# A change to a kernel

A Trainium2 kernel in raw Bass. Each change is traced through the code before it is run; then its result is given, and at the end why.

## The inputs

The reference program's inputs, by name, type and shape:

~~~text
x: float32 [8, 512, 256]
ctx_1024: float32 [8, 64, 256]
condB_tau: float32 [8]
fside_BxS2_0: float32 [8, 64]
condB_pt: float32 [8]
_lenS2: int32 [8]
L0_xcond_Wq: float32 [256, 256]
L0_xcond_bq: float32 [256]
L0_xcond_Wk: float32 [256, 256]
L0_xcond_bk: float32 [256]
L0_xcond_Wv: float32 [256, 256]
L0_xcond_bv: float32 [256]
L0_xcond_Wo: float32 [256, 256]
L0_xcond_bo: float32 [256]
L0_ffn_gate_w: float32 [256, 8]
L0_ffn_w1: float32 [8, 256, 512]
L0_ffn_b1: float32 [8, 512]
L0_ffn_ln1_g: float32 [8, 512]
L0_ffn_ln1_b: float32 [8, 512]
L0_ffn_w2: float32 [8, 512, 256]
L0_ffn_b2: float32 [8, 256]
L0_ffn_ln_g: float32 [256]
L0_ffn_ln_b: float32 [256]
L1_xcond_Wq: float32 [256, 256]
L1_xcond_bq: float32 [256]
L1_xcond_Wk: float32 [256, 256]
L1_xcond_bk: float32 [256]
L1_xcond_Wv: float32 [256, 256]
L1_xcond_bv: float32 [256]
L1_xcond_Wo: float32 [256, 256]
L1_xcond_bo: float32 [256]
L1_ffn_W1: float32 [256, 1024]
L1_ffn_b1: float32 [1024]
L1_ffn_quantum_phases: float32 [1024]
L1_ffn_quantum_weights_real: float32 [1024]
L1_ffn_quantum_weights_imag: float32 [1024]
L1_ffn_W2: float32 [1024, 256]
L1_ffn_b2: float32 [256]
L2_xcond_W_a: float32 [256, 256]
L2_xcond_W_c: float32 [256, 512]
L2_ffn_router_w: float32 [8, 256]
L2_ffn_w1: float32 [8, 1024, 256]
L2_ffn_b1: float32 [8, 1024]
L2_ffn_w2: float32 [8, 256, 1024]
L2_ffn_b2: float32 [8, 256]
L3_xcond_Wq: float32 [256, 256]
L3_xcond_bq: float32 [256]
L3_xcond_Wk: float32 [256, 256]
L3_xcond_bk: float32 [256]
L3_xcond_Wv: float32 [256, 256]
L3_xcond_bv: float32 [256]
L3_xcond_Wo: float32 [256, 256]
L3_xcond_bo: float32 [256]
L3_ffn_w_gate: float32 [1024, 256]
L3_ffn_w_up: float32 [1024, 256]
L3_ffn_w_down: float32 [256, 1024]
~~~

## The kernel

This version passes the check below. Parts that the changes do not touch are left out, as marked.

~~~python
from contextlib import ExitStack
import numpy as np
import concourse.bass as bass
from concourse import mybir
F32 = mybir.dt.float32
BF16 = mybir.dt.bfloat16
I32 = mybir.dt.int32
U32 = mybir.dt.uint32
ALU = mybir.AluOpType
ACT = mybir.ActivationFunctionType
AX = mybir.AxisListType
P = 128
NB, SEQ, D = 8, 512, 256
TPB = SEQ // P
NT = NB * TPB
DC = D // P
S = 64
# ... lines 18 to 24 left out
E, TOPK = 8, 2
F0, F1, F2, F3 = 512, 1024, 1024, 1024
NTILES = TOPK * NT + E - 1
EPS = 1e-5
MAGIC = 1.5 * 2.0 ** 23
TWO_PI = 2.0 * np.pi
WINDOW, DEV_POW = 16.0, 128.0
C_ID, C_TRI, C_ONE = 0, P, 2 * P
# ... lines 33 to 35 left out
C_P = C_L + S
C_E = C_P + 1
C_J = C_E + E
C_PART = C_J + NTILES
# ... lines 40 to 46 stand in the diff
    c[:, C_ID:C_ID + P] = np.eye(P)
    c[:, C_TRI:C_TRI + P] = p[:, None] < p[None, :]
    c[:, C_ONE:C_ONE + P] = 1.0
# ... lines 50 to 53 left out
    c[:, C_E:C_E + E] = E - np.arange(E)
    c[:, C_J:C_J + NTILES] = np.arange(NTILES)
    c[:, C_PART] = p
# ... lines 57 to 62 stand in the diff
        eng.wait_ge(sem, value)
def over_batches(eng, step, count=NB):
    step(0, 0, True, False)
    with eng.Fori(0, (count - 2) // 2) as i:
        step(i * 2 + 1, 1, False, False)
        step(i * 2 + 2, 0, False, False)
    step(count - 1, 1, False, True)
# ... lines 70 to 78 left out
class Core:
    def __init__(self, nc, ctx, a):
        self.nc, self.a = nc, a
        self.stale = []
        sem = lambda n: ctx.enter_context(nc.semaphore(n))
        self.zeroed, self.const_in = sem("zeroed"), sem("const_in")
# ... lines 85 to 88 left out
        sb = lambda n, s, d=F32: ctx.enter_context(nc.sbuf_tensor(n, s, d))
        self.x = sb("x_res", [P, NT * D])
        self.cst = sb("cst", [P, C_N])
# ... lines 92 to 102 left out
        self.x_in, self.small_in = [sem(f"x_in{b}") for b in range(NB)], sem("small_in")
        self.zs = nc.dram_tensor("rows_in", [(1 + NT) * P, D], F32, kind="Internal").ap()
# ... lines 105 to 111 stand in the diff
        self.arriving, self.loading = None, True
        self.f1_in, self.win_in, self.f3_in = sem("f1_in"), sem("win_in"), sem("f3_in")
# ... lines 114 to 119 stand in the diff
    ctx = ExitStack()
    sb = lambda n, s, d=F32: ctx.enter_context(nc.sbuf_tensor(n, s, d))
    def ps(name, shape, dtype=F32):
        size = int(np.prod(shape[1:]))
        words = size // (2 if dtype == BF16 else 1)
        at, taken[0] = taken[0], taken[0] + -(-words // BANK)
        assert taken[0] <= 8, name
        ap = k.psum[:, at * BANK:at * BANK + words]
        if dtype == BF16:
            ap = ap.bitcast(BF16)
        return ap if len(shape) == 2 else ap.rearrange("p (a b) -> p a b", a=shape[1])
    def sem(name):
        handle = ctx.enter_context(nc.semaphore(name))
        k.stale.append(handle)
        return handle
    return ctx, sb, ps, sem
# ... lines 136 to 147 left out
def load_stage(nc, k):
    ctx, sb, ps, sem = scoped(k)
    a = k.a
    with ctx:
        zero_set, ones_set = sem("ld_zero_set"), sem("ld_ones")
        with nc.Block() as block:
# ... lines 154 to 158 left out
            def _(act):
                act.dma_start(k.cst[:, :], a["cst"]).then_inc(k.small_in, 16)
# ... lines 161 to 174 left out
class Norm:
    def __init__(self, k, sem, name, shift=None):
        self.k, self.shift = k, shift
# ... lines 178 to 180 left out
    def statistics(self, dve, n, at=None):
        at = self.k.xt(n) if at is None else at
# ... lines 183 to 191 left out
    def root(self, pool, b):
        k, tiles = self.k, bass.ds(b * TPB, TPB)
# ... lines 194 to 203 left out
class LoopNorm(Norm):
    def moments(self, dve, b):
        k, ch = self.k, self.chain
        tiles = bass.ds(b * TPB, TPB)
# ... lines 208 to 221 left out
        k, tiles = self.k, bass.ds(b * TPB, TPB)
# ... lines 223 to 251 left out
        act.activation(got, got, ACT.Copy, scale=k.wt[0][:, n:n + 1]).then_inc(self.scaled, 1)
# ... lines 253 to 269 left out
def load_attention(eng, k, L, names="qkvo"):
    for c in names:
        eng.dma_start(k.att_w[c][:, :, :], k.a[f"L{L}_xcond_W{c}"]).then_inc(k.att_in, 16)
    for c in names:
        t, src = k.att_b["qkvo".index(c)], k.a[f"L{L}_xcond_b{c}"]
        eng.dma_start(t[:, :], src if c in "qk" else src.partition_broadcast(P)).then_inc(k.att_in, 16)
def attention(nc, k, L):
    ctx, sb, ps, sem = scoped(k)
    a = k.a
    nm = f"a{L}_"
    W = DC * GW
    SLOTS = HPC // 2
    with ctx:
# ... lines 283 to 286 left out
        shift = sb(nm + "shift", [P, NT])
        zT = sb(nm + "zT", [P, DC, SEQ])
# ... lines 289 to 292 left out
        of = sb(nm + "of", [P, 2, DK])
# ... lines 294 to 308 left out
        z_done, xb_done = sem(nm + "z_done"), sem(nm + "xb_done")
# ... lines 310 to 317 left out
        normed = NormedArrival(k, sb, sem, nm + "ar_", shift) if k.arriving == 0 else None
        k.arriving = None
        coming = arrival or normed
        in_norm = coming.norm if coming else Norm(k, sem, nm + "in", shift) if loading else None
        centred = in_norm.centred if in_norm else sem(nm + "centred")
        router = RouterFront(k, sb, sem, nm + "r_", L, 2) if L == 0 else None
        late_ps, late_copied = sem(nm + "late_ps"), sem(nm + "late_copied")
        out_norm = Norm(k, sem, nm + "out", k.shift if router else None)
# ... lines 326 to 329 left out
        if loading:
            rest = sb(nm + "rest", [P, NB * S])
# ... lines 332 to 334 left out
        with nc.Block() as block:
# ... lines 336 to 354 left out
            def _(pool):
# ... lines 356 to 359 left out
                for j in range(2):
                    pool.memset(of[j * S:(j + 1) * S, j, :], 1.0).then_inc(va_init, 1)
# ... lines 362 to 367 stand in the diff
                    pool.tensor_tensor(xs, xs, bo[:, None, :].to_broadcast([P, TPB, D]), ALU.add).then_inc(xb_done, 1)
# ... lines 369 to 386 left out
                for b in range(NB):
# ... lines 388 to 401 left out
                            normed.gain(pool, b + 3)
                    if in_norm and b + 2 < NB:
# ... lines 404 to 409 stand in the diff
                        for t in range(2, TPB):
                            arrival.add_first(pool, (b + 3) * TPB + t)
                    if not coming and b + 1 < NB:
                        add_bias(b + 1)
                    if router:
                        if b == 0:
                            pool.wait_ge(router.post_in, 16)
                        if b > 2:
                            router.add_post(pool, b - 3)
# ... lines 419 to 424 left out
            def _(pe):
                def turn(b, c):
                    if c == 0:
                        pe.wait_ge(z_done, b + 1)
# ... lines 429 to 470 left out
                def values(b, s, u):
# ... lines 472 to 474 left out
                    for c in range(DC):
                        for bank, own in ((val_b, True), (sum_b, False)):
                            for i in range(SLOTS):
                                slot = i // 2 * SLOTS + c * 2 + i % 2
# ... lines 479 to 666 left out
            def _(dve):
# ... lines 668 to 720 left out
                    def then(n, op):
                        op.then_inc(split, 1)
                        dve.wait_ge(split, n)
# ... lines 724 to 735 left out
                def step(b, s):
                    more = b + 1 < NB
                    for t in range(TPB):
# ... lines 739 to 760 left out
                        if normed:
                            if t == (0 if b else 1) and b + 3 < NB:
                                normed.sum_statistics(dve, b + 3)
                            if t == 2 and b + 2 < NB:
# ... lines 765 to 770 stand in the diff
                            for i in (0, 1):
# ... lines 772 to 831 left out
                if router:
                    take_logits(AHEAD - 1)
def dispatch(nc, k, L):
    ctx, sb, ps, sem = scoped(k)
    nm = f"r{L}_"
# ... lines 837 to 845 stand in the diff
            words = -(-width // (2 if dtype == BF16 else 1))
            at, taken[0] = taken[0], taken[0] + words
            assert taken[0] <= 3 * DC * SEQ
            part = work[:, at:at + words]
# ... lines 850 to 861 stand in the diff
        top = [sb(f"{nm}top{j}", [P, NT]) for j in range(TOPK)]
        gap, den = sb(nm + "gap", [P, NT]), sb(nm + "den", [P, NT])
        rank, turn_of, tile_of = (sb(nm + n, [P, TOPK * NT]) for n in ("rank", "turn", "tile"))
        cnt = [sb(f"{nm}cnt{j}", [P, E]) for j in range(3)]
# ... lines 866 to 915 stand in the diff
                    pe.wait_ge(lo_done, c + 1)
                    pe.wait_ge(slot_done, c + 1)
                    for i in range(NJ):
                        mm = pe.matmul(idb[:, 0:2 * NTILES], at_slot[s][:, i, :],
# ... lines 920 to 925 stand in the diff
                    act.wait_ge(zT_ps, t + 1)
                    act.activation(zT[:, :, t * P:(t + 1) * P], bank[t][:, 0:D].rearrange("p (c q) -> p c q", c=DC),
                                   ACT.Copy).then_inc(zT_copied, 1)
                for t in range(TPB):
                    n = EARLY + t
                    act.activation(z[:, t * D:(t + 1) * D], k.xt(n), ACT.Identity, bias=k.shift[:, n:n + 1],
                                   scale=k.rstd[:, n:n + 1]).then_inc(z_done, 1)
# ... lines 933 to 959 stand in the diff
                count = [0]
                def then(op):
# ... lines 962 to 969 stand in the diff
                        then(dve.tensor_reduce(largest, src, AX.X, ALU.max))
                        then(dve.tensor_tensor(found, src, bc(largest[:, :, None]), ALU.is_equal))
                        then(dve.tensor_tensor(found, found, bc(k.cst[:, None, C_E:C_E + E]), ALU.mult))
                        then(dve.tensor_reduce(code[:, tiles], found, AX.X, ALU.max))
# ... lines 974 to 1000 stand in the diff
                then(dve.tensor_scalar(den[:, :], k.wt[1][:, :], 1.0, None, ALU.add))
                then(dve.reciprocal(k.wt[0][:, :], den[:, :]))
                then(dve.tensor_tensor(k.wt[1][:, :], k.wt[1][:, :], k.wt[0][:, :], ALU.mult))
                dve.wait_ge(place_ps, 1)
# ... lines 1005 to 1011 stand in the diff
                then(dve.tensor_scalar(turn_of[:, :], turn_of[:, :], MAGIC, None, ALU.add))
                then(dve.tensor_scalar(turn_of[:, :], turn_of[:, :], MAGIC, None, ALU.subtract))
                then(dve.scalar_tensor_tensor(slot16[:, :], turn_of[:, :], -float(P), rank[:, :], ALU.mult, ALU.add))
                then(dve.tensor_scalar(tiles[:, :], tiles[:, :], P - 1.0, 1.0 / P, ALU.add, ALU.mult))
                then(dve.tensor_scalar(tiles[:, :], tiles[:, :], -(0.5 - 0.5 / P), MAGIC, ALU.add, ALU.add))
                then(dve.tensor_scalar(tiles[:, :], tiles[:, :], MAGIC, None, ALU.subtract))
                src = tiles
                for sh, dst in ((1, cnt[1]), (2, cnt[2]), (4, cnt[1])):
                    dve.tensor_copy(dst[:, 0:sh], src[:, 0:sh]).then_inc(v, 1)
                    count[0] += 1
                    then(dve.tensor_tensor(dst[:, sh:E], src[:, sh:E], src[:, 0:E - sh], ALU.add))
                    src = dst
                end, start = cnt[1], cnt[2]
                then(dve.tensor_tensor(start[:, :], end[:, :], tiles[:, :], ALU.subtract))
                then(dve.tensor_tensor(each(prod), each(hot), start[:, None, :].to_broadcast([P, TOPK * NT, E]), ALU.mult))
                then(dve.tensor_reduce(tile_of[:, :], each(prod), AX.X, ALU.add))
                then(dve.tensor_tensor(tile16[:, :], tile_of[:, :], turn_of[:, :], ALU.add))
                for c in range(CHUNKS):
                    s, own = c % 2, slice(c * NJ, (c + 1) * NJ)
                    wait_pos(dve, ids_ps, c - 1)
                    dve.tensor_tensor(at_tile[s][:, :, :], tiles16[:, None, :].to_broadcast([P, NJ, NTILES]),
# ... lines 1033 to 1043 stand in the diff
                then(dve.tensor_scalar(over[:, :], row[:, :], float(P + NT * P), -float(NT * P), ALU.is_ge, ALU.mult))
                then(dve.tensor_tensor(k.src[:, :], row[:, :], over[:, :], ALU.add))
# ... lines 1046 to 1052 stand in the diff
    step(1, 1, True, lambda d: True)
    with eng.Fori(1, loop) as i:
        step(i * 2, 0, False, lambda d: True)
        step(i * 2 + 1, 1, False, lambda d: True)
    for j in range(2 * loop, NTILES):
        step(j, j % 2, False, lambda d, j=j: j + d < NTILES)
# ... lines 1059 to 1066 left out
def experts(nc, k, L):
    ctx, sb, ps, sem = scoped(k)
    a = k.a
    nm = f"e{L}_"
# ... lines 1071 to 1074 left out
    with ctx:
# ... lines 1076 to 1092 left out
        y_b = ps(nm + "py", [P, 512])
        x_in, y_out = k.row_in, k.row_out
        past = [16 * k.mixtures * ((NTILES + 1 - s) // 2) for s in range(2)]
# ... lines 1096 to 1236 left out
def experts_gelu(nc, k):
    ctx, sb, ps, sem = scoped(k)
    a = k.a
    nm = "e2_"
    F, FC = F2, F2 // P
    N1 = DC * F
    with ctx:
# ... lines 1244 to 1253 left out
        past = [16 * k.mixtures * ((NTILES + 1 - s) // 2) for s in range(2)]
        xT_ps, xT_copied, w_copied, h_ps, gelu_done, y_ps, y_done = (
            sem(nm + c) for c in ("xT_ps", "xT_copied", "w_copied", "h_ps", "gelu_done", "y_ps", "y_done"))
        owner = lambda eng, j: eng.value_load(k.owner[0:1, bass.ds(j, 1)], min_val=0, max_val=E - 1)
        with nc.Block() as block:
# ... lines 1259 to 1323 left out
            def _(dve):
# ... lines 1325 to 1329 left out
                def step(j, s, first, more):
# ... lines 1331 to 1334 left out
                    if not first:
                        wait_pos(dve, y_out[s], j * 8 + (past[s] - (8 if s else 0)))
# ... lines 1337 to 1343 left out
            def _(pool):
                for j in range(3):
                    fetch_rows(pool, k, j, xin, xT_ps)
                for j in range(NTILES):
                    if j + 3 < NTILES:
# ... lines 1349 to 1366 stand in the diff
        sp.wait_ge(self.z_done, TPB * (r + 1))
        sp.dma_start(self.k.zs[P + r * SEQ:P + (r + 1) * SEQ, :].rearrange("(t p) d -> p t d", p=P),
                     self.z[r % 2][:, :, :]).then_inc(self.stored[r % 2], 16)
    def all_stored(self, sp):
        for s in range(2):
            sp.wait_ge(self.stored[s], 16 * ((AHEAD + 1 - s) // 2))
    def normalise(self, act, m, centred):
        k, r, t = self.k, m // TPB, m % TPB
        if t == 0:
            act.wait_ge(centred, r + 1)
            if r > 1:
                act.wait_ge(self.copied, TPB * (r - 1))
                act.wait_ge(self.stored[r % 2], 16 * (r // 2))
        act.activation(self.z[r % 2][:, t, :], k.xt(m), ACT.Identity, bias=k.shift[:, m:m + 1],
                       scale=k.rstd[:, m:m + 1]).then_inc(self.z_done, 1)
    def turn(self, pe, m, dst):
        pe.wait_ge(self.z_done, m + 1)
        for c in range(DC):
            mm = pe.transpose(dst[:, c * P:(c + 1) * P], self.z[m // TPB % 2][:, m % TPB, c * P:(c + 1) * P], self.k.ident)
        return mm
    def logits(self, pe, r, dst, copied=None):
        pe.wait_ge(self.gate_in, 16)
# ... lines 1389 to 1408 stand in the diff
        self.k = k
# ... lines 1410 to 1420 stand in the diff
        eng.wait_ge(self.rows_in[b % R], 48 * (b // R) + 48)
    def fetch(self, sp, b):
        wait_pos(sp, self.x_done, b - R + 1)
        at = P + b * SEQ
        src = self.k.zs[at:at + SEQ, :].rearrange("(t p) d -> p t d", p=P)
        sp.dma_start(self.u[b % R], src).then_inc(self.rows_in[b % R], 16)
        for j in range(TOPK):
# ... lines 1428 to 1433 stand in the diff
            for t in range(TPB):
                n, at = b * TPB + t, self.u[b % R][:, t, :]
# ... lines 1436 to 1438 left out
                dve.scalar_tensor_tensor(at, self.y[j][b % R][:, t, :], self.k.wt[j][:, n:n + 1], at,
                                         ALU.mult, ALU.add).then_inc(done, 1)
    def scale(self, act, j, b):
        self.landed(act, b)
        for t in range(TPB):
            n, at = b * TPB + t, self.y[j][b % R][:, t, :]
            o = act.activation(at, at, ACT.Copy, scale=self.k.wt[j][:, n:n + 1])
        o.then_inc(self.scaled, 1)
    def sum(self, pool, b):
        u = self.u[b % R]
        for j, done in enumerate((self.part, self.summed)):
# ... lines 1450 to 1452 left out
            pool.tensor_tensor(u, u, self.y[j][b % R], ALU.add).then_inc(done, TPB)
# ... lines 1454 to 1458 left out
    def normalise_sum(self, act, b):
        act.wait_ge(self.u_norm.centred, b + 1)
        for t in range(TPB):
            n, at = b * TPB + t, self.u[b % R][:, t, :]
            o = act.activation(at, at, ACT.Identity, bias=self.u_shift[:, n:n + 1], scale=self.k.rstd[:, n:n + 1])
        o.then_inc(self.u_done, 1)
    def gain(self, eng, b):
        u = self.u[b % R]
# ... lines 1467 to 1473 stand in the diff
    def statistics(self, dve, b):
        dve.wait_ge(self.x_done, b + 1)
# ... lines 1476 to 1478 left out
def expert_rows(k, j, b):
    at = P + (j * NT + b * TPB) * P
    return k.ys[at:at + SEQ, :].rearrange("(t p) d -> p t d", p=P)
def load_expert_constants(eng, k, L):
    for t, (name, spread) in zip(k.expert_constants, (("b2", True), ("bt", False), ("b1", True), ("gt", False)
                                                      )[:4 if L == 0 else 2]):
        src = k.a[f"L{L}_ffn_{name}"]
        eng.dma_start(t[:, :], src.partition_broadcast(P) if spread else src).then_inc(k.const_in, 16)
        k.consts += 16
def mixture(nc, k, L):
    ctx, sb, ps, sem = scoped(k)
# ... lines 1490 to 1492 left out
        k.owner = sb(f"x{L}_owner", [1, NTILES], I32)
# ... lines 1494 to 1502 left out
def load_quantum(eng, k):
    for t, src in zip(k.f1, ("L1_ffn_W1", "L1_ffn_W2", "L1_ffn_par")):
        eng.dma_start(t[:, :, :], k.a[src]).then_inc(k.f1_in, 16)
    eng.dma_start(k.f1[3][:, :], k.a["L1_ffn_b2"].partition_broadcast(P)).then_inc(k.f1_in, 16)
def load_window(eng, k):
    wa, wc, pt, ln = k.win
    for t, src in ((wa, "L2_Wa"), (wc, "L2_Wc")):
        eng.dma_start(t[:, :, :], k.a[src]).then_inc(k.win_in, 16)
    for t, src in ((pt, "pt"), (ln, "len")):
        eng.dma_start(t[:, :], k.a[src].partition_broadcast(P)).then_inc(k.win_in, 16)
# ... lines 1513 to 1515 left out
def quantum_ffn(nc, k):
    ctx, sb, ps, sem = scoped(k)
    nm = "f1_"
# ... lines 1519 to 1521 left out
    with ctx:
# ... lines 1523 to 1525 left out
        zT = [sb(f"{nm}zT{s}", [P, DC, SEQ]) for s in range(2)]
# ... lines 1527 to 1534 left out
        z_done, b_done, zT_ps, zT_copied, h_ps, u_done, near_done, frac, sine, mixed, q_done, y_ps, x_added = (
            sem(nm + n) for n in ("z", "b", "zT_ps", "zT_copied", "h_ps", "u", "near", "frac", "sine",
                                  "mixed", "q", "y_ps", "x"))
        with nc.Block() as block:
# ... lines 1539 to 1542 left out
            def _(pool):
                pool.wait_ge(w_in, 64)
                def bias(b):
                    pool.wait_ge(z_done, b + 1)
                    xs = k.x[:, bass.ds(b * (TPB * D), TPB * D)].rearrange("p (t d) -> p t d", t=TPB)
# ... lines 1548 to 1569 left out
                def then(op):
                    n[0] += 1
                    op.then_inc(v, 1)
                    dve.wait_ge(v, n[0])
# ... lines 1574 to 1728 left out
def window_attention(nc, k):
    ctx, sb, ps, sem = scoped(k)
    nm = "a2_"
    a = k.a
    with ctx:
        wa, wc, pt, ln = k.win
        lo, hi, lf = sb(nm + "lo", [P, NB]), sb(nm + "hi", [P, NB]), sb(nm + "lf", [P, NB])
# ... lines 1736 to 1739 left out
        zT = [sb(f"{nm}zT{s}", [P, DC, SEQ]) for s in range(2)]
# ... lines 1741 to 1750 left out
        router, r_ps = RouterFront(k, sb, sem, nm + "r_", 2, 1), sem(nm + "r_ps")
# ... lines 1752 to 1759 left out
        with nc.Block() as block:
# ... lines 1761 to 1777 left out
            def _(dve):
                n = [0]
                def then(op):
                    n[0] += 1
                    op.then_inc(v, 1)
                    dve.wait_ge(v, n[0])
# ... lines 1784 to 1808 left out
                def softmax(b, s, between):
                    p = pr[s][:, :, :]
                    at = lambda t: t[:, bass.ds(b, 1), :].to_broadcast([P, TPB, S])
# ... lines 1812 to 1816 left out
                    dve.tensor_tensor(p, p, at(neg), ALU.add).then_inc(s_masked, 1)
                    dve.wait_ge(s_masked, b + 1)
                    dve.tensor_reduce(mx[:, :], p, AX.X, ALU.max).then_inc(s_max, 1)
                    dve.wait_ge(s_max, b + 1)
                    dve.tensor_tensor(p, p, bt(mx), ALU.subtract).then_inc(s_sub, 1)
                    between()
                    dve.wait_ge(e_done, b + 1)
                    dve.tensor_reduce(sm[:, :], p, AX.X, ALU.add).then_inc(s_sum, 1)
# ... lines 1825 to 1828 left out
                def residual(b, s):
                    dve.wait_ge(t_done, (b + 1) * TPB)
                    xs = k.x[:, bass.ds(b * (TPB * D), TPB * D)].rearrange("p (t d) -> p t d", t=TPB)
                    dve.tensor_tensor(xs, th[s][:, :, :], xs, ALU.add).then_inc(x_added, 1)
# ... lines 1833 to 1837 left out
                def step(b, s, after):
# ... lines 1839 to 1841 left out
                    if after(2):
# ... lines 1843 to 1848 stand in the diff
                for b in range(NB):
                    step(b, b % 2, lambda d, b=b: b + d < NB)
                residual(NB - 1, 1)
# ... lines 1852 to 1857 stand in the diff
            def _(act):
                act.wait_ge(v, 2)
                act.activation(gauss[:, :], dist[:, :], ACT.Exp, scale=-1.0 / DEV_POW).then_inc(ga, 1)
                def copy(b, s):
                    act.wait_ge(zT_ps, b + 1)
                    wait_pos(act, y_ps, (b - 1) * TPB)
                    act.activation(zT[s][:, :, :], bank[:, :, :], ACT.Copy).then_inc(zT_copied, 1)
                def take_rows(r, half, rb=rb):
                    act.wait_ge(r_ps, 2 * r + half + 1)
                    to = router.zT[0][:, :, half * 2 * P:(half + 1) * 2 * P].rearrange("p c (t q) -> p t c q", t=2)
                    act.activation(to, rb[:, :].rearrange("p (t c q) -> p t c q", t=2, c=DC),
                                   ACT.Copy).then_inc(router.copied, 2)
                def take_logits(r):
                    act.wait_ge(router.lg_ps, r + 1)
                    act.activation(router.taken(r), tb[:, D:LG], ACT.Copy).then_inc(router.lg_read, 1)
                def step(b, s, after):
# ... lines 1874 to 1880 left out
                    act.activation(pT[:, :], tb[:, 0:TPB // 2 * P], ACT.Copy).then_inc(t_copied, 1)
# ... lines 1882 to 1989 left out
        self.z_done, self.z_max, self.z_clip, self.z_scale, self.z_round = (
            sem(nm + n) for n in ("z_head", "z_max", "z_clip", "z_scale", "z_round"))
# ... lines 1992 to 2043 left out
def ternary_ffn(nc, k, out):
    ctx, sb, ps, sem = scoped(k)
    nm = "f3_"
    a = k.a
    FC = F3 // P
    with ctx:
# ... lines 2050 to 2065 left out
        z_done, z_max, z_clip, z_scale, z_gain, z_round, x_ps, x_copied = (
            sem(nm + n) for n in ("z", "z_max", "z_clip", "z_scale", "z_gain", "z_round", "x_ps", "x_copied"))
# ... lines 2068 to 2070 left out
        stored = sem(nm + "stored")
# ... lines 2072 to 2074 left out
        with nc.Block() as block:
# ... lines 2076 to 2185 left out
            def _(pe):
# ... lines 2187 to 2216 left out
                def step(b, s, after):
                    for t in range(TPB):
                        m = b * TPB + t
                        ahead = (m + 2, t + 2, s) if t < TPB - 2 else (m + 2, t + 2 - TPB, 1 - s)
# ... lines 2221 to 2242 left out
            def _(sp):
                def step(b, s, first, last):
                    sp.wait_ge(x_added, b * TPB + TPB)
                    xs = k.x[:, bass.ds(b * (TPB * D), TPB * D)].rearrange("p (t d) -> p t d", t=TPB)
# ... lines 2247 to 2254 left out
def store_stage(nc, k, out):
    ctx, sb, ps, sem = scoped(k)
    with ctx:
        stored = sem("stored")
        with nc.Block() as block:
            @block.sync
            def _(sp):
                for b in range(NB):
                    sp.dma_start(out[b].rearrange("(t p) d -> p t d", p=P),
                                 k.x[:, b * TPB * D:(b + 1) * TPB * D].rearrange("p (t d) -> p t d", t=TPB)
                                 ).then_inc(stored, 16)
                sp.wait_ge(stored, 16 * NB)
def build(nc, a, out, stages="a0 m0 a1 f1 w2 m2 a3 f3"):
    nothing = lambda sp: None
    with ExitStack() as ctx:
# ... lines 2270 to 2275 left out
        room = lambda n, words: weights.enter_context(nc.sbuf_tensor(n, [P, words], F32))
        def run(st, ahead=nothing):
# ... lines 2278 to 2295 left out
        def first_stage(st):
            return todo[0] == st
# ... lines 2298 to 2304 stand in the diff
        if "m0" in todo:
            run("m0")
            weights.close()
        if "m2" in todo:
            before = k.w_count if "m0" in todo else 0
# ... lines 2310 to 2316 stand in the diff
                    sb("f1_b2", [P, D]))
            k.win = (sb("a2_wa", [P, DC, D]), sb("a2_wc", [P, 2 * DC, D]), sb("a2_pt", [P, NB]),
# ... lines 2319 to 2358 left out
    for L in (0, 1, 3):
# ... lines 2360 to 2366 left out
    for L, w1, w2 in ((0, i["L0_ffn_w1"], i["L0_ffn_w2"]),
                      (2, i["L2_ffn_w1"].transpose(0, 2, 1), i["L2_ffn_w2"].transpose(0, 2, 1))):
# ... lines 2369 to 2397 left out
~~~

## The check

Each version is built for the chip and then run in the instruction-level simulator with its race detector on. The run must end, and the outputs must be finite and agree with the reference within bounds. A version can fail by a data race, a semaphore race, a deadlock, NaN or inf, wrong values, a read of memory that it has not written, or a refusal by the build. The simulator fills memory that was never written with NaN and refuses most reads of bytes that still belong to an earlier tile. The race detector takes semaphore waits and drains, with what follows from them, as order. Queue order serves between TensorE's matmuls and transposes, except in the row-tile case below; on another engine it does not order a compute instruction's write after an earlier compute instruction's read, whatever the distance. It also counts as data races, when nothing orders them, two engines on one PSUM bank and 32-partition quadrant, reads included; two matmuls from different row tiles of one tiling mode into one bank and quadrant; and two Pool instructions in which different Q7 cores both read or both write the same 16 partitions, the cores being counted from each operand's start partition. A wait on an engine's compute instruction covers its earlier compute instructions. Most reads of SBUF or PSUM bytes last written under another tensor's name are refused, padding included.

## Change 1, to the kernel above

~~~diff
--- before.py
+++ after.py
@@ -40,7 +40,11 @@
 C_HI = C_PART + 1
 C_I = C_HI + TOPK * NT
 C_SPARE = C_I + P
-C_N = C_SPARE + NTILES
+C_MINE = C_SPARE + NTILES
+C_WHEN = C_MINE + 1
+C_N = C_WHEN + 2
+GQ = P // TPB
+ROUTE = NB * P + NT * E + E + DC * GQ
 def constants():
     c = np.zeros((P, C_N), np.float32)
     p = np.arange(P)
@@ -57,6 +61,9 @@
     c[:, C_HI:C_HI + TOPK * NT] = 1 + np.arange(TOPK * NT)
     c[:, C_I:C_I + P] = p
     c[:, C_SPARE:C_SPARE + NTILES] = P * (1 + TOPK * NT + np.arange(NTILES)) + p[:, None]
+    c[:, C_MINE] = E - p % E
+    for i in range(2):
+        c[:, C_WHEN + i] = i * (NT // 2) + p // E
     return c
 def wait_pos(eng, sem, value):
     if not (isinstance(value, int) and value <= 0):
@@ -105,7 +112,7 @@
         self.ys = nc.dram_tensor("rows_out", [(1 + TOPK * NT + NTILES) * P, D], F32, kind="Internal").ap()
         self.src, self.dst = (sb(n, [P, NTILES], U32) for n in ("src", "dst"))
         self.wt = [sb(f"wt{j}", [P, NT]) for j in range(TOPK)]
-        self.gate, self.shift = sb("gate", [P, DC, E]), sb("shift", [P, NT])
+        self.shift = sb("shift", [P, NT])
         self.att_w = {c: sb("att_w" + c, [P, DC, D]) for c in "qkvo"}
         self.att_b = [sb("att_b" + c, [P, DC if c in "qk" else D]) for c in "qkvo"]
         self.att_in, self.att_loads = sem("att_in"), 0
@@ -114,6 +121,14 @@
         self.ident = self.cst[:, C_ID:C_ID + P]
     def xt(self, n):
         return self.x[:, bass.ds(n * D, D)]
+    def set_route(self, room):
+        at = NB * P
+        self.lgT = room[:, 0:at].rearrange("p (b q) -> p b q", b=NB)
+        both = room[:, at:at + NT * E + E].bitcast(BF16)
+        self.earlier = [both[:, i * (NT * E + E):i * (NT * E + E) + NT * E] for i in range(2)]
+        self.same = [both[:, i * (NT * E + E) + NT * E:(i + 1) * (NT * E + E)] for i in range(2)]
+        at += NT * E + E
+        self.gate = room[:, at:at + DC * GQ].rearrange("p (c e) -> p c e", c=DC)
 BANK = 512
 def scoped(k):
     nc, taken = k.nc, [0]
@@ -362,6 +377,8 @@
                 pool.wait_ge(va_init, 2)
                 if ternary:
                     ternary.constants(pool)
+                if router:
+                    router.clear_gate(pool)
                 def add_bias(b):
                     pool.wait_ge(z_done, b + 1)
                     xs = k.x[:, b * (TPB * D):(b + 1) * (TPB * D)].rearrange("p (t d) -> p t d", t=TPB)
@@ -404,6 +421,8 @@
                         in_norm.root(pool, b + 2)
                     if normed and b + 3 < NB:
                         normed.add_sum(pool, b + 3)
+                    if normed and b == 2:
+                        normed.add_post(pool)
                     if b >= lag:
                         out_norm.root(pool, b - lag)
                     if arrival and b + 3 < NB:
@@ -765,6 +784,8 @@
                                 normed.statistics(dve, b + 2)
                         if loading and b + 2 < NB and t == 1:
                             statistics(b + 2)
+                        if router and n == 2:
+                            router.order(dve)
                         if t == 3 - lag and b >= lag:
                             out_norm.moments(dve, b - lag)
                         if ternary and t == 1:
@@ -837,9 +858,6 @@
     NJ = TOPK * NT // CHUNKS
     EARLY = AHEAD * TPB
     with ctx:
-        gate = k.gate
-        if L == 0:
-            post_b, post_in = sb(nm + "post_b", [P, D]), sem(nm + "post_in")
         work = sb(nm + "work", [P, 4 * DC * SEQ])
         taken = [0]
         def late(width, dtype=F32):
@@ -850,12 +868,11 @@
             return part.bitcast(BF16) if dtype == BF16 else part
         z = work[:, 3 * DC * SEQ:4 * DC * SEQ]
         zT = work[:, 0:DC * SEQ].rearrange("p (c q) -> p c q", c=DC)
-        lgt = k.lgt.rearrange("p (t e) -> p t e", t=NT)
         eq, rest = (sb(nm + n, [P, NT, E]) for n in ("eq", "rest"))
         chosen = k.zero[:, :].rearrange("p (t e) -> p t e", t=NT)
         old = {c: k.att_w[c][:, :, :].rearrange("p c d -> p (c d)") for c in "qkvo"}
         hot, prod = (old[c].rearrange("p (j t e) -> p j t e", j=TOPK, t=NT) for c in "vo")
-        ahead, total = [prod[:, 0, :, :], rest], eq
+        counts = sb(nm + "counts", [P, 2, P], BF16)
         code = sb(nm + "code", [P, NT])
         slots16, tiles16 = sb(nm + "slots16", [P, P], BF16), sb(nm + "tiles16", [P, NTILES], BF16)
         slot16, tile16 = (sb(nm + n, [P, TOPK * NT], BF16) for n in ("slot16", "tile16"))
@@ -866,50 +883,58 @@
         at_slot = [old[c].bitcast(BF16).rearrange("p (i q) -> p i q", i=NJ) for c in "qk"]
         at_tile = [late(NJ * NTILES, BF16).rearrange("p (i t) -> p i t", i=NJ) for s in range(2)]
         names = [late(NJ * 2 * NTILES, BF16).rearrange("p (i a t) -> p i a t", i=NJ, a=2) for s in range(2)]
-        ended = late(NTILES * E).rearrange("p (t e) -> p t e", t=NTILES)[0:1, :, :]
-        last = late(NTILES)[0:1, :]
+        past, whose, mine = late(E), late(1), late(NTILES)
         ids = late(2 * NTILES).rearrange("p (a t) -> p a t", a=2)
         row, over = late(NTILES), late(NTILES)
         bank, lg = [ps(f"{nm}bank{t}", [P, 512]) for t in range(TPB)], ps(nm + "lg", [P, 512])
-        pp, idb = ps(nm + "pp", [P, 512]), ps(nm + "ids", [P, 512])
-        (stored, z_done, zT_ps, zT_copied, lg_ps, lg_read, selected, v, chosen_done, place_ps, gap_done, gap_exp,
-         hot_done, slot_done, hi_done, lo_done, ids_ps) = (
-            sem(nm + c) for c in ("stored", "z_done", "zT_ps", "zT_copied", "lg_ps", "lg_read", "selected", "v",
-                                  "chosen", "place_ps", "gap", "gap_exp", "hot", "slot", "hi", "lo", "ids_ps"))
+        early = ps(nm + "early", [P, 2 * 512])
+        pp, idb = (early[:, i * 512:(i + 1) * 512] for i in range(2))
+        told = ps(nm + "told", [P, 512])
+        by_tile = lambda t: t.rearrange("p (t x) -> p t x", x=GQ)[:, :, 0:E]
+        (stored, z_done, zT_ps, zT_copied, early_ps, lgT_ps, lgT_copied, lg_ps, selected, v, chosen_done, count_ps,
+         count_copied, place_ps, gap_done, gap_exp, hot_done, slot_done, hi_done, lo_done, ids_ps, owned, owner_ps) = (
+            sem(nm + c) for c in ("stored", "z_done", "zT_ps", "zT_copied", "early_ps", "lgT_ps", "lgT_copied", "lg_ps",
+                                  "selected", "v", "chosen", "count_ps", "counts", "place_ps", "gap", "gap_exp", "hot",
+                                  "slot", "hi", "lo", "ids_ps", "owned", "owner_ps"))
         with nc.Block() as block:
             @block.sync
             def _(sp):
-                if L == 0:
-                    sp.dma_start(post_b[:, :], k.a["L0_ffn_ln_b"].partition_broadcast(P)).then_inc(post_in, 16)
                 for b in range(NB):
                     k.late(sp, b)
                 sp.wait_ge(z_done, TPB)
                 sp.dma_start(k.zs[P + AHEAD * SEQ:P + NB * SEQ, :].rearrange("(t p) d -> p t d", p=P),
                              z.rearrange("p (t d) -> p t d", t=TPB)).then_inc(stored, 16)
-                sp.wait_ge(selected, 2)
+                sp.wait_ge(place_ps, 1)
                 load_expert_constants(sp, k, L)
                 sp.wait_ge(stored, 16)
                 sp.wait_ge(k.zeroed, 16)
             @block.tensor
             def _(pe):
                 flat = lambda t: t.rearrange("p t e -> p (t e)")
+                for b in range(AHEAD):
+                    mm = pe.transpose(early[:, b * P:(b + 1) * P], k.lgT[:, b, :], k.ident)
+                mm.then_inc(early_ps, 1)
                 for t in range(TPB):
                     pe.wait_ge(z_done, t + 1)
                     for c in range(DC):
                         mm = pe.transpose(bank[t][:, c * P:(c + 1) * P], z[:, t * D + c * P:t * D + (c + 1) * P], k.ident)
                     mm.then_inc(zT_ps, 1)
-                for t in range(TPB):
-                    pe.wait_ge(zT_copied, t + 1)
-                    for c in range(DC):
-                        mm = pe.matmul(lg[:, t * E:(t + 1) * E], zT[:, c, t * P:(t + 1) * P], gate[:, c, :],
-                                       start=(c == 0), stop=(c == DC - 1))
-                mm.then_inc(lg_ps, 1)
+                pe.wait_ge(zT_copied, TPB)
+                gate_products(pe, k, zT, lg[:, 0:P]).then_inc(lgT_ps, 1)
+                pe.wait_ge(lgT_copied, 1)
+                pe.transpose(lg[:, P:2 * P], k.lgT[:, AHEAD, :], k.ident).then_inc(lg_ps, 1)
                 pe.wait_ge(chosen_done, 1)
+                for i in range(2):
+                    mm = pe.matmul(told[:, i:i + 1], flat(chosen)[:, i * P:(i + 1) * P], k.cst[:, C_ONE:C_ONE + 1],
+                                   start=True, stop=True)
+                mm.then_inc(count_ps, 1)
                 pe.matmul(pp[:, 0:NT * E], k.cst[:, C_TRI:C_TRI + P], flat(chosen), start=True, stop=False)
-                pe.wait_ge(chosen_done, 2)
-                pe.matmul(pp[:, 0:NT * E], k.cst[:, C_ONE:C_ONE + P], flat(total[:, :, :]), start=False, stop=True)
-                pe.matmul(pp[:, NT * E:NT * E + E], k.cst[:, C_ONE:C_ONE + P], ahead[STEPS % 2][:, NT - 1, :],
-                          start=True, stop=True).then_inc(place_ps, 1)
+                pe.wait_ge(count_copied, 1)
+                for i in range(2):
+                    pe.matmul(told[:, E:2 * E], counts[:, i, :], k.same[i], start=(i == 0), stop=(i == 1))
+                for i in range(2):
+                    mm = pe.matmul(pp[:, 0:NT * E], counts[:, i, :], k.earlier[i], start=False, stop=(i == 1))
+                mm.then_inc(place_ps, 1)
                 for c in range(CHUNKS):
                     s = c % 2
                     pe.wait_ge(hi_done, c + 1)
@@ -920,6 +945,9 @@
                                        names[s][:, i, :, :].rearrange("p a t -> p (a t)"),
                                        start=(c == 0 and i == 0), stop=(c == CHUNKS - 1 and i == NJ - 1))
                     mm.then_inc(ids_ps, 1)
+                pe.wait_ge(owned, 1)
+                pe.matmul(told[:, P:P + NTILES], k.cst[:, C_ONE:C_ONE + P], mine[:, :],
+                          start=True, stop=True).then_inc(owner_ps, 1)
             @block.scalar
             def _(act):
                 def copy(t):
@@ -933,27 +961,27 @@
                     if t > 0:
                         copy(t - 1)
                 copy(TPB - 1)
+                act.wait_ge(lgT_ps, 1)
+                act.activation(k.lgT[:, AHEAD, :], lg[:, 0:P], ACT.Copy).then_inc(lgT_copied, 1)
+                act.wait_ge(count_ps, 1)
+                act.activation(counts[:, :, :], told[:, 0:2, None].to_broadcast([P, 2, P]),
+                               ACT.Copy).then_inc(count_copied, 1)
                 act.wait_ge(gap_done, 1)
                 act.activation(k.wt[1][:, :], gap[:, :], ACT.Exp).then_inc(gap_exp, 1)
                 for c in range(CHUNKS):
                     s = c % 2
                     act.wait_ge(hot_done, c + 1)
-                    for i in range(NJ // 2):
+                    for i in range(HI_ACT):
                         act.activation(names[s][:, i, 0, :], at_tile[s][:, i, :], ACT.Copy, scale=1.0 + c * NJ + i)
                     act.activation(names[s][:, :, 1, :], at_tile[s][:, :, :], ACT.Copy,
                                    scale=k.cst[:, C_PART:C_PART + 1]).then_inc(lo_done, 1)
             @block.gpsimd
             def _(pool):
-                if L == 0:
-                    pool.wait_ge(post_in, 16)
-                    pool.wait_ge(z_done, TPB)
-                    xs = k.x[:, AHEAD * (TPB * D):NB * (TPB * D)].rearrange("p (t d) -> p t d", t=TPB)
-                    pool.tensor_tensor(xs, xs, post_b[:, None, :].to_broadcast([P, TPB, D]), ALU.add)
                 for c in range(CHUNKS):
                     s = c % 2
                     pool.wait_ge(hot_done, c + 1)
-                    hi = k.cst[:, C_HI + c * NJ + NJ // 2:C_HI + (c + 1) * NJ, None].to_broadcast([P, NJ // 2, NTILES])
-                    pool.tensor_tensor(names[s][:, NJ // 2:, 0, :], at_tile[s][:, NJ // 2:, :], hi,
+                    hi = k.cst[:, C_HI + c * NJ + HI_ACT:C_HI + (c + 1) * NJ, None].to_broadcast([P, NJ - HI_ACT, NTILES])
+                    pool.tensor_tensor(names[s][:, HI_ACT:, 0, :], at_tile[s][:, HI_ACT:, :], hi,
                                        ALU.mult).then_inc(hi_done, 1)
             @block.vector
             def _(dve):
@@ -962,8 +990,7 @@
                     count[0] += 1
                     op.then_inc(v, 1)
                     dve.wait_ge(v, count[0])
-                def select(tiles):
-                    src = lgt[:, tiles, :]
+                def select(tiles, src):
                     bc = lambda t: t.to_broadcast([P, tiles.stop - tiles.start, E])
                     for j in range(TOPK):
                         largest, mine, found = top[j][:, tiles], hot[:, j, tiles, :], eq[:, tiles, :]
@@ -974,27 +1001,15 @@
                         then(dve.tensor_tensor(mine, found, bc(code[:, tiles, None]), ALU.is_equal))
                         if j == 0:
                             then(dve.scalar_tensor_tensor(rest[:, tiles, :], mine, -3e38, src, ALU.mult, ALU.add))
-                            dve.sem_inc(selected, 1)
                             src = rest[:, tiles, :]
                 then(dve.tensor_copy(slots16[:, :], k.cst[:, C_I:C_I + P]))
                 then(dve.tensor_copy(tiles16[:, :], k.cst[:, C_J:C_J + NTILES]))
-                select(slice(0, EARLY))
+                dve.wait_ge(early_ps, 1)
+                select(slice(0, EARLY), by_tile(early[:, 0:AHEAD * P]))
                 dve.wait_ge(lg_ps, 1)
-                dve.tensor_copy(lgt[:, EARLY:NT, :], lg[:, 0:TPB * E].rearrange("p (t e) -> p t e", t=TPB)
-                                ).then_inc(lg_read, 1)
-                dve.wait_ge(lg_read, 1)
-                select(slice(EARLY, NT))
+                select(slice(EARLY, NT), by_tile(lg[:, P:2 * P]))
                 dve.wait_ge(k.zeroed, 16)
                 then(dve.tensor_tensor(chosen[:, :, :], hot[:, 0, :, :], hot[:, 1, :, :], ALU.add))
-                dve.sem_inc(chosen_done, 1)
-                src = chosen
-                for i in range(STEPS):
-                    sh, dst = 1 << i, ahead[(i + 1) % 2]
-                    dve.tensor_copy(dst[:, 0:sh, :], src[:, 0:sh, :]).then_inc(v, 1)
-                    count[0] += 1
-                    then(dve.tensor_tensor(dst[:, sh:NT, :], src[:, sh:NT, :], src[:, 0:NT - sh, :], ALU.add))
-                    src = dst
-                then(dve.tensor_tensor(total[:, :, :], src[:, :, :], chosen[:, :, :], ALU.subtract))
                 dve.sem_inc(chosen_done, 1)
                 dve.tensor_tensor(gap[:, :], top[1][:, :], top[0][:, :], ALU.subtract).then_inc(gap_done, 1)
                 dve.wait_ge(gap_exp, 1)
@@ -1005,7 +1020,7 @@
                 both = lambda t: t[:, :, :, :].rearrange("p j t e -> p j (t e)")
                 each = lambda t: t[:, :, :, :].rearrange("p j t e -> p (j t) e")
                 tiles = cnt[0]
-                then(dve.tensor_copy(tiles[:, :], pp[:, NT * E:NT * E + E]))
+                then(dve.tensor_copy(tiles[:, :], told[:, E:2 * E]))
                 then(dve.tensor_tensor(both(prod), both(hot), pp[:, None, 0:NT * E].to_broadcast([P, TOPK, NT * E]), ALU.mult))
                 then(dve.tensor_reduce(rank[:, :], each(prod), AX.X, ALU.add))
                 then(dve.tensor_scalar(turn_of[:, :], rank[:, :], 1.0 / P, -(0.5 - 0.5 / P), ALU.mult, ALU.add))
@@ -1033,11 +1048,10 @@
                                       tile16[:, own, None].to_broadcast([P, NJ, NTILES]), ALU.is_equal).then_inc(hot_done, 1)
                     dve.tensor_tensor(at_slot[s][:, :, :], slots16[:, None, :].to_broadcast([P, NJ, P]),
                                       slot16[:, own, None].to_broadcast([P, NJ, P]), ALU.is_equal).then_inc(slot_done, 1)
-                wide = lambda t: t.to_broadcast([1, NTILES, E])
-                then(dve.tensor_tensor(ended[:, :, :], wide(k.cst[0:1, C_J:C_J + NTILES, None]), wide(end[0:1, None, :]),
-                                       ALU.is_ge))
-                then(dve.tensor_reduce(last[:, :], ended[:, :, :], AX.X, ALU.add))
-                then(dve.tensor_scalar(k.owner[:, :], last[:, :], E - 1.0, None, ALU.min))
+                then(dve.tensor_scalar(past[:, :], end[:, :], k.cst[:, C_PART:C_PART + 1], None, ALU.is_le))
+                then(dve.tensor_reduce(whose[:, :], past[:, :], AX.X, ALU.add))
+                then(dve.tensor_scalar(mine[:, :], k.ident[:, 0:NTILES], whose[:, :], None, ALU.mult))
+                dve.sem_inc(owned, 1)
                 dve.wait_ge(ids_ps, CHUNKS)
                 then(dve.tensor_copy(ids[:, :, :], idb[:, 0:2 * NTILES].rearrange("p (a t) -> p a t", a=2)))
                 then(dve.scalar_tensor_tensor(row[:, :], ids[:, 0, :], float(P), ids[:, 1, :], ALU.mult, ALU.add))
@@ -1046,7 +1060,9 @@
                 then(dve.scalar_tensor_tensor(over[:, :], row[:, :], float(P), k.cst[:, C_SPARE:C_SPARE + NTILES],
                                               ALU.is_lt, ALU.mult))
                 then(dve.tensor_tensor(k.dst[:, :], row[:, :], over[:, :], ALU.add))
-CHUNKS, STEPS = 8, 5
+                dve.wait_ge(owner_ps, 1)
+                then(dve.tensor_scalar(k.owner[:, :], told[0:1, P:P + NTILES], E - 1.0, None, ALU.min))
+CHUNKS, HI_ACT = 8, 6
 def over_tiles(eng, step, ahead):
     loop = (NTILES - ahead) // 2
     step(0, 0, True, lambda d: True)
@@ -1349,18 +1365,38 @@
                         fetch_rows(pool, k, j + 3, xin, xT_ps)
                     send_rows(pool, k, j, y, y_done)
                 rows_sent(pool, k)
+def gate_products(pe, k, zT, dst):
+    for c in range(DC):
+        for t in range(TPB):
+            mm = pe.matmul(dst[t * GQ:(t + 1) * GQ, :], k.gate[:, c, :], zT[:, c, t * P:(t + 1) * P],
+                           start=(c == 0), stop=(c == DC - 1))
+    return mm
 class RouterFront:
     def __init__(self, k, sb, sem, nm, L, buffers):
         self.k, self.L = k, L
         self.z = [sb(f"{nm}z{s}", [P, TPB, D]) for s in range(2)]
         self.zT = [sb(f"{nm}zT{s}", [P, DC, SEQ]) for s in range(buffers)]
-        self.gate_in, self.z_done, self.copied, self.lg_ps, self.lg_read = (
-            sem(nm + n) for n in ("gate_in", "z_done", "copied", "lg_ps", "lg_read"))
+        self.gate_zero, self.gate_in, self.z_done, self.copied, self.lg_ps, self.lg_read, self.same_done = (
+            sem(nm + n) for n in ("gate_zero", "gate_in", "z_done", "copied", "lg_ps", "lg_read", "same"))
         self.stored = [sem(f"{nm}stored{s}") for s in range(2)]
         if L == 0:
             self.post_b, self.post_in = sb(nm + "post_b", [P, D]), sem(nm + "post_in")
+    def clear_gate(self, pool):
+        pool.memset(self.k.gate[:, :, :], 0.0).then_inc(self.gate_zero, 1)
+    def order(self, dve):
+        k = self.k
+        for i in range(2):
+            dve.tensor_scalar(k.same[i], k.cst[:, C_E:C_E + E], k.cst[:, C_MINE:C_MINE + 1], None,
+                              ALU.is_equal).then_inc(self.same_done, 1)
+        dve.wait_ge(self.same_done, 2)
+        for i in range(2):
+            dve.scalar_tensor_tensor(k.earlier[i].rearrange("p (t e) -> p t e", t=NT),
+                                     k.cst[:, C_J:C_J + NT, None].to_broadcast([P, NT, E]),
+                                     k.cst[:, C_WHEN + i:C_WHEN + i + 1],
+                                     k.same[i][:, None, :].to_broadcast([P, NT, E]), ALU.is_gt, ALU.mult)
     def load(self, sp):
-        sp.dma_start(self.k.gate[:, :, :], self.k.a[f"L{self.L}_gate"]).then_inc(self.gate_in, 16)
+        sp.wait_ge(self.gate_zero, 1)
+        sp.dma_start(self.k.gate[:, :, 0:E], self.k.a[f"L{self.L}_gate"]).then_inc(self.gate_in, 16)
         if self.L == 0:
             sp.dma_start(self.post_b[:, :], self.k.a["L0_ffn_ln_b"].partition_broadcast(P)).then_inc(self.post_in, 16)
     def store(self, sp, r):
@@ -1389,20 +1425,16 @@
         pe.wait_ge(self.copied, TPB * (r + 1) if copied is None else copied)
         wait_pos(pe, self.lg_read, r)
         zT = self.zT[r % len(self.zT)]
-        for t in range(TPB):
-            for c in range(DC):
-                mm = pe.matmul(dst[:, t * E:(t + 1) * E], zT[:, c, t * P:(t + 1) * P], self.k.gate[:, c, :],
-                               start=(c == 0), stop=(c == DC - 1))
-        mm.then_inc(self.lg_ps, 1)
+        gate_products(pe, self.k, zT, dst).then_inc(self.lg_ps, 1)
     def taken(self, r):
-        return self.k.lgt[:, r * TPB * E:(r + 1) * TPB * E]
+        return self.k.lgT[:, r, :]
     def add_post(self, pool, r):
         k = self.k
         pool.wait_ge(self.z_done, TPB * (r + 1))
         xs = k.x[:, r * (TPB * D):(r + 1) * (TPB * D)].rearrange("p (t d) -> p t d", t=TPB)
         pool.tensor_tensor(xs, xs, self.post_b[:, None, :].to_broadcast([P, TPB, D]), ALU.add)
 AHEAD = NB - 1
-LG = D + TPB * E
+LG = D + P
 R = 3
 class NormedArrival:
     def __init__(self, k, sb, sem, nm, shift):
@@ -1410,11 +1442,12 @@
         part = lambda i: k.w2[:, i * (TPB * D):(i + 1) * (TPB * D)].rearrange("p (t d) -> p t d", t=TPB)
         self.u = [part(r) for r in range(R)]
         self.y = [[part(R + R * j + r) for r in range(R)] for j in range(TOPK)]
-        self.g = sb(nm + "g", [P, D])
+        self.g, self.post_b = sb(nm + "g", [P, D]), sb(nm + "post_b", [P, D])
         self.u_shift = sb(nm + "u_shift", [P, NT])
         self.rows_in = [sem(f"{nm}rows_in{r}") for r in range(R)]
         self.g_in, self.scaled, self.part, self.summed, self.u_done, self.u_scaled, self.x_done = (
             sem(nm + c) for c in ("g_in", "scaled", "part", "summed", "u_done", "u_scaled", "x_done"))
+        self.post_in, self.post_done = sem(nm + "post_in"), sem(nm + "post_done")
         self.u_norm = Norm(k, sem, nm + "u", self.u_shift)
         self.norm = Norm(k, sem, nm + "in", shift)
     def landed(self, eng, b):
@@ -1428,6 +1461,8 @@
             sp.dma_start(self.y[j][b % R], expert_rows(self.k, j, b)).then_inc(self.rows_in[b % R], 16)
         if b == 0:
             sp.dma_start(self.g[:, :], self.k.a["L0_ffn_ln_g"].partition_broadcast(P)).then_inc(self.g_in, 16)
+        if b == R:
+            sp.dma_start(self.post_b[:, :], self.k.a["L0_ffn_ln_b"].partition_broadcast(P)).then_inc(self.post_in, 16)
     def sum_alone(self, dve, b):
         self.landed(dve, b)
         for j in range(TOPK):
@@ -1467,7 +1502,13 @@
         eng.wait_ge(self.g_in, 16)
         eng.wait_ge(self.u_done, b + 1)
         eng.tensor_tensor(u, u, self.g[:, None, :].to_broadcast([P, TPB, D]), ALU.mult).then_inc(self.u_scaled, 1)
+    def add_post(self, pool):
+        xs = self.k.x[:, AHEAD * (TPB * D):NB * (TPB * D)].rearrange("p (t d) -> p t d", t=TPB)
+        pool.wait_ge(self.post_in, 16)
+        pool.tensor_tensor(xs, xs, self.post_b[:, None, :].to_broadcast([P, TPB, D]), ALU.add).then_inc(self.post_done, 1)
     def add_sum(self, eng, b):
+        if b == AHEAD:
+            eng.wait_ge(self.post_done, 1)
         xs = self.k.x[:, b * (TPB * D):(b + 1) * (TPB * D)].rearrange("p (t d) -> p t d", t=TPB)
         eng.wait_ge(self.u_scaled, b + 1)
         eng.tensor_tensor(xs, xs, self.u[b % R], ALU.add).then_inc(self.x_done, 1)
@@ -1843,6 +1884,8 @@
                         normalise(b + 2, s)
                     if not is_first(b):
                         statistics(b - 1)
+                    else:
+                        router.order(dve)
                 normalise(1, 1)
                 dve.wait_ge(ga, 1)
                 prepare(0, 0)
@@ -1852,6 +1895,7 @@
                 statistics(NB - 1)
             @block.gpsimd
             def _(pool):
+                router.clear_gate(pool)
                 for b in range(NB):
                     norm.root(pool, b)
             @block.scalar
@@ -2298,7 +2342,7 @@
         if "m0" in todo:
             k.w1, k.w2 = room("m0_w1", E * DC * F0), room("m0_w2", E * F0 // P * D)
             k.w_count = 16 * 2 * E
-            k.lgt = room("m0_lgt", NT * E)
+            k.set_route(room("m0_route", ROUTE))
             k.late = (lambda eng, b: m0_weights(eng) if b == 0 else None) if first_stage("m0") else lambda eng, b: None
         if "a0" in todo:
             run("a0", m0_weights if "m0" in todo else nothing)
@@ -2310,7 +2354,7 @@
             k.w_count = before + 16 * 2 * E
             k.w2 = room("m2_w2", E * F2 // P * D)
             k.b2_room = room("x2_b2", E * D)
-            k.lgt = k.b2_room[:, 0:NT * E]
+            k.set_route(k.b2_room[:, 0:ROUTE])
         with ExitStack() as small:
             sb = lambda n, s, d=F32: small.enter_context(nc.sbuf_tensor(n, s, d))
             k.f1 = (sb("f1_w1", [P, DC, F1]), sb("f1_w2", [P, F1 // P, D]), sb("f1_par", [P, 4, F1 // P]),
~~~

### Trace

1. Inventory, in diff order.
- Constants: `C_MINE`, `C_WHEN`, `GQ` = 32, `ROUTE`; `constants()` fills three new columns.
- Core: persistent `gate` goes; `set_route` carves `lgT`, `earlier`, `same`, `gate` from a room.
- Attention: `clear_gate`, `normed.add_post` at b == 2, `router.order` at n == 2.
- Dispatch: new `counts`, `past`, `whose`, `mine`, PSUM `early`, `told`; prefix scan, `lgt` and post_b removed; the constants DMA now waits on `place_ps`; owner comes from a matmul; ACT takes 6 products of 8, Pool 2.
- RouterFront: gate products transposed, `LG` = D + P.
- NormedArrival: `post_b`, `post_in`, `post_done`.
- Window attention: `order` and `clear_gate`. Build: `set_route` twice.

2. Room arithmetic. `ROUTE` = 8·128 + 32·8 + 8 + 2·32 = 1352 words. `b2_room` holds 8·256 = 2048, so the slice fits. The 264 words at 1024 become 528 bf16: earlier[0] 0..255, same[0] 256..263, earlier[1] 264..519, same[1] 520..527. Gate takes words 1288..1351. Nothing overlaps and every start is aligned to its element. SBUF grows by about 4.4 KB around a0/m0 and 1 KB in a1; the total cannot be formed from the printed lines.

3. Is gate defined in all 32 columns before PE reads it? Pool memsets it and increments `gate_zero`; SP waits for 1, then writes columns 0:8 and increments `gate_in` by 16; `logits` waits 16. Columns 8..31 are ordered transitively. In w2 `clear_gate` is Pool's first instruction. In a0 it follows `va_init`, which Pool's own memsets raise; four lines above are left out. No printed wait forms a cycle.

4. `gate_products`. lhsT is gate[:, c, :], [128, 32]; rhs is [128, 128]; the outputs start at partitions 0, 32, 64, 96. The Trainium skill's tensor engine page puts column tiles at exactly those starts. K is 128, so there is one row tile. For c=0, start clears bits for its own quadrant only, as the PSUM page has it per bank × quadrant; c=1 of each quadrant accumulates there. Could the t loop inside c destroy another t's partial? No, the quadrants differ. The last matmul carries the increment, and matmuls complete in order. Output [t·32+e, q] is what `taken(r)` copies as [P, 128]; `tb[:, D:LG]` is columns 256..383, inside one bank and clear of the printed 0:256 use.

5. Early transposes. b=0 writes columns 0..127, b=3 384..511, b=6 768..895: none straddles a bank. All seven lgT slices come from the preceding attention block, with zero rows for unused gate columns. `by_tile` gives [P, 28, 8] with x=32, matching `slice(0, 28)`. Each DVE instruction has one PSUM input. PSUM total: 4 banks + lg + 2 + told = 8, which the assertion allows.

6. Last batch. PE waits `zT_copied` 4, writes lg[:, 0:128]; ACT waits `lgT_ps`, copies, increments; PE transposes into lg[:, 128:256]; DVE waits `lg_ps`. At each point a single engine holds the lg bank. ACT's four copies never depend on the later PE work, so this chain runs through.

7. Reuse of `early` as pp and idb. DVE's reads finish with `then` waits before `chosen_done`; PE writes pp after that wait. idb follows on PE. DVE's read of pp and PE's fill of idb are on separate banks.

8. Counts. told[p, i] sums chosen column i·128+p, at most 128, exact in bf16. `same` is 1 where e = p%8; `earlier` is 1 where also t > i·16 + p//8. Trial: column t'=17, e=3 is i=1, p=11, threshold 16+1=17, so t≥18 receives it. That is the strict prefix. told[:, 8:16] becomes the expert total on all partitions. `C_J` has 71 columns, enough for 32.

9. Accumulation bits. The pp group opens with start=True over 256 columns; told's starts are in another bank; the two later pp matmuls use start=False and add. told[:, 0:2] is copied before the start on told[:, 8:16], guarded by `count_copied`. Mixed fp32 and bf16 matmuls both land in fp32 PSUM.

10. Does the constants DMA overwrite live route bytes in m2? `place_ps` is raised by the final pp matmul, after every read of earlier, same, gate and lgT; ACT's write to lgT precedes it through `lgT_copied`. That placement closes it.

11. Owner. past[p, e] = end[e] ≤ p, whose[p] its sum, mine the diagonal; the ones matmul gives whose[j] on each row, for j<71<128. This equals the former count of j ≥ end. DVE incs `owned` after its waits; told columns 128..198 are read after `owner_ps`. `min` with 7 remains. Late allocation: 284·2 + 568·2 + 8+1+71+142+71+71 = 2068 ≤ 3072.

12. Progress in dispatch. DVE: chosen, gap, waits `gap_exp`. ACT: waits `count_ps` then `gap_done`. PE gives `count_ps` on `chosen_done` and later needs `count_copied`. No cycle. sb and sem both named "counts": "gap" already does the same in working code. ACT's 0..5 plus Pool's 6..7 cover NJ=8, with C_HI offset 6 matching; reuse of names is held by `ids_ps` c−1.

13. Moved post bias. The DMA is issued in fetch(3), which waits `x_done` 1. Pool at b=2 waits `post_in` 16, adds to batch 7 and raises `post_done`; `add_sum(7)` comes at b=4 and waits 1. Batch 5's add at b=2 does not touch those columns. Fetch(3) is already needed by `add_sum(3)` at b=0, so no new cycle appears.

14. `order` writes same, waits `same_done` 2, then reads it. Its final writes end with the block, as `add_post` in a0 also does without an increment. It runs for b=0 in w2; in a0 the definition of n is left out, though any single early trip suffices.

15. Weighing. Every printed count, bank and bit closes. The riskiest new access is the DMA of b2 over the route bytes, closed by `sp.wait_ge(place_ps, 1)`. Remaining doubt is SBUF space and hidden a0 lines. The forecast is that the version passes.

Verdict before the run: it passes the check (chance of passing: 82 in 100).

### Result

The version passed the check. It also gave the right result on a Trainium2 chip.

## Why change 1 passed

A near version failed with a data race:

~~~text
RaceCondition: Single-core race (core 0)
READ(x2_b2) without proper synchronization with prior op WRITE(x2_b2) that updates const_in to 80, but this READ only waited on const_in >= 64. The prior op is SDMA packets on HWDGE queue of SP (qSPDynamicHW) engines 0,1,2,3,4,5,6,7,8,9,10,11,12,13,14,15 (#137 on engine 0).
Prior Instruction I-10779 :  SP DMACopy wait:S[r2_selected]>=2 out=[dt.float32@x2_b2_set:[[2048, 128], [1, 2048]]] in=[dt.float32@in_L2_ffn_b2_set:[[0, 128], [1, 2048]]] queue=qSPDynamicHW mode=Copy oob_is_err=True cce_op=AluOpType.bypass single_packet=False ant_dge_precooked=True  update:S[const_in]+=16
[cut]
~~~

From that version to this one:

~~~diff
--- before.py
+++ after.py
@@ -905,5 +905,5 @@
                 sp.dma_start(k.zs[P + AHEAD * SEQ:P + NB * SEQ, :].rearrange("(t p) d -> p t d", p=P),
                              z.rearrange("p (t d) -> p t d", t=TPB)).then_inc(stored, 16)
-                sp.wait_ge(selected, 2)
+                sp.wait_ge(place_ps, 1)
                 load_expert_constants(sp, k, L)
                 sp.wait_ge(stored, 16)
@@ -1002,5 +1002,4 @@
                         if j == 0:
                             then(dve.scalar_tensor_tensor(rest[:, tiles, :], mine, -3e38, src, ALU.mult, ALU.add))
-                            dve.sem_inc(selected, 1)
                             src = rest[:, tiles, :]
                 then(dve.tensor_copy(slots16[:, :], k.cst[:, C_I:C_I + P]))
~~~

In stage m2 the route tables lie in the bias room: `k.set_route(k.b2_room[:, 0:ROUTE])`. `ROUTE` is 1352 of that room's 2048 words, and the first DMA of `load_expert_constants` overwrites all 2048 (`x2_b2`, [1, 2048] on 128 partitions in the message).

The near version released it with `sp.wait_ge(selected, 2)`. The second `dve.sem_inc(selected, 1)` falls inside the second `select`, after the `lgT` and gate reads but before `chosen_done`. PE reads `k.same[i]` and `k.earlier[i]` only after `chosen_done` and `count_copied`, so nothing kept the DMA off those tables. The message names that DMA, waiting on `r2_selected` >= 2 and raising `const_in` to 80, against a READ that had waited only for 64. The text is cut before the reader, which is likely one of those `told` or `pp` matmuls.

Here `sp.wait_ge(place_ps, 1)` waits on the last `pp` matmul. It is the last reader of the tables, and matmuls complete in program order (tensor engine page). The gate, `lgT` and ACT's `lgT` write come earlier through `lgT_copied`.

The old kernel's `lgt` was safe with `selected` because its last read came before the second increment. The rule, from the code and the message: a DMA over bytes that compute instructions read must be ordered, by waits or drains and what follows from them, after every earlier such reader.

The trace in hindsight. Step 10 decided it: it names the DMA over the route bytes and closes it with `place_ps`, raised after the last read of `earlier`. Recounted: 1024 + 264 + 64 = 1352 words, `late` 2068 of at most 3072 among the printed calls, threshold 16 + 1 = 17, `add_sum(7)` at b=4. Steps 2, 3 and 14 rested partly on left-out lines: the SBUF total, a0's Pool lines, and `n` in a0. The pass settles that the space suffices and that those lines neither deadlock nor leave tables unwritten.

To carry over. When a change puts new tables into a room that a later DMA overwrites, find the last reader of each table on every engine and check that the DMA's wait is raised after it, since a semaphore that covered the old contents may fire too early.
